# Phase-weighted starting priorities for the kernel's static list scheduler

A Trainium2 kernel in Tile, reviewed for correctness before it was run.

## The reference

~~~python
import numpy as np
import jax
import jax.numpy as jnp
def _softmax(x, axis=-1):
    return jax.nn.softmax(x, axis=axis)
def _gelu(x):
    return jax.nn.gelu(x, approximate=True)
def _silu(x):
    return jax.nn.silu(x)
def _sigmoid(x):
    return jax.nn.sigmoid(x)
def _layernorm(x, axis=-1, eps=1e-05):
    m = jnp.mean(x, axis=axis, keepdims=True)
    v = jnp.var(x, axis=axis, keepdims=True)
    return (x - m) / jnp.sqrt(v + eps)
def _scatter_add(tgt, idx, src, axis=0):
    return tgt.at[idx].add(src)
def _segment_sum(src, seg, n):
    return jax.ops.segment_sum(src, seg, n)
kernel_name = 'mk_macaron_d1_jaxref_r8_0ca6c4'
def setup_inputs(seed: int=0):
    np.random.seed(seed)
    _w = jnp.asarray
    def _L0_attn_setup():
        import jax, jax.numpy as jnp
        import numpy as np
        B, S, H = (8, 512, 128)
        WIN = 128
        TOPK = max(1, int(WIN * 0.25))
        EPS = 1e-05
        NEG_SLOPE = 0.01
        key = jax.random.key(seed)
        ks = jax.random.split(key, 8)
        w_scale = 1.0 / np.sqrt(H)
        return {'x': jax.random.normal(ks[0], (B, S, H), jnp.float32), 'Wq': jax.random.uniform(ks[1], (H, H), jnp.float32, -w_scale, w_scale), 'bq': jax.random.uniform(ks[2], (H,), jnp.float32, -w_scale, w_scale), 'Wk': jax.random.uniform(ks[3], (H, H), jnp.float32, -w_scale, w_scale), 'bk': jax.random.uniform(ks[4], (H,), jnp.float32, -w_scale, w_scale), 'Wv': jax.random.uniform(ks[5], (H, H), jnp.float32, -w_scale, w_scale), 'bv': jax.random.uniform(ks[6], (H,), jnp.float32, -w_scale, w_scale), 'gamma': jnp.ones((H,), jnp.float32), 'beta': jnp.zeros((H,), jnp.float32)}
    _L0_attn_in = _L0_attn_setup()
    def _L0_ffn_setup():
        import jax, jax.numpy as jnp
        import numpy as np
        LN_EPS = 1e-05
        def _swiglu(h, w_gate_up, w_down):
            gu = h @ w_gate_up.T
            gate, up = jnp.split(gu, 2, axis=-1)
            return jax.nn.silu(gate) * up @ w_down.T
        key = jax.random.key(seed)
        ks = jax.random.split(key, 6)
        d_model, d_ff, E = (128, 512, 8)
        shared_d_ff = d_ff // 4
        routed_d_ff = d_ff - shared_d_ff
        B, S = (4, 256)
        x = jax.random.normal(ks[0], (B, S, d_model), dtype=jnp.float32)
        ln_gamma = jnp.ones((d_model,), jnp.float32)
        ln_beta = jnp.zeros((d_model,), jnp.float32)
        router_w = jax.random.normal(ks[1], (E, d_model), jnp.float32) * 0.02
        gate_up_w = jax.random.normal(ks[2], (E, 2 * routed_d_ff, d_model), jnp.float32) * (1.0 / np.sqrt(d_model))
        down_w = jax.random.normal(ks[3], (E, d_model, routed_d_ff), jnp.float32) * (1.0 / np.sqrt(routed_d_ff))
        shared_gate_up_w = jax.random.normal(ks[4], (2 * shared_d_ff, d_model), jnp.float32) * (1.0 / np.sqrt(d_model))
        shared_down_w = jax.random.normal(ks[5], (d_model, shared_d_ff), jnp.float32) * (1.0 / np.sqrt(shared_d_ff))
        return dict(x=x, ln_gamma=ln_gamma, ln_beta=ln_beta, router_w=router_w, gate_up_w=gate_up_w, down_w=down_w, shared_gate_up_w=shared_gate_up_w, shared_down_w=shared_down_w)
    _L0_ffn_in = _L0_ffn_setup()
    _d = {'L0_attn_x': _L0_attn_in['x'], 'L0_attn_Wq': _L0_attn_in['Wq'], 'L0_attn_bq': _L0_attn_in['bq'], 'L0_attn_Wk': _L0_attn_in['Wk'], 'L0_attn_bk': _L0_attn_in['bk'], 'L0_attn_Wv': _L0_attn_in['Wv'], 'L0_attn_bv': _L0_attn_in['bv'], 'L0_attn_gamma': _L0_attn_in['gamma'], 'L0_attn_beta': _L0_attn_in['beta'], 'L0_ffn_ln_gamma': _L0_ffn_in['ln_gamma'], 'L0_ffn_ln_beta': _L0_ffn_in['ln_beta'], 'L0_ffn_router_w': _L0_ffn_in['router_w'], 'L0_ffn_gate_up_w': _L0_ffn_in['gate_up_w'], 'L0_ffn_down_w': _L0_ffn_in['down_w'], 'L0_ffn_shared_gate_up_w': _L0_ffn_in['shared_gate_up_w'], 'L0_ffn_shared_down_w': _L0_ffn_in['shared_down_w']}
    _x0 = _d['L0_attn_x']
    _d['L0_attn_x'] = jax.random.normal(jax.random.fold_in(jax.random.key(seed), 1), (8, 512, 128), dtype=_x0.dtype)
    del _x0
    return _d
def reference(L0_attn_x, L0_attn_Wq, L0_attn_bq, L0_attn_Wk, L0_attn_bk, L0_attn_Wv, L0_attn_bv, L0_attn_gamma, L0_attn_beta, L0_ffn_ln_gamma, L0_ffn_ln_beta, L0_ffn_router_w, L0_ffn_gate_up_w, L0_ffn_down_w, L0_ffn_shared_gate_up_w, L0_ffn_shared_down_w):
    def _L0_attn_ref(x, Wq, bq, Wk, bk, Wv, bv, gamma, beta):
        import jax, jax.numpy as jnp
        import numpy as np
        B, S, H = (8, 512, 128)
        WIN = 128
        TOPK = max(1, int(WIN * 0.25))
        EPS = 1e-05
        NEG_SLOPE = 0.01
        b, s, h = x.shape
        nw = s // WIN
        xw = x.reshape(b, nw, WIN, h)
        q = jnp.einsum('bnwh,oh->bnwo', xw, Wq) + bq
        k = jnp.einsum('bnwh,oh->bnwo', xw, Wk) + bk
        v = jnp.einsum('bnwh,oh->bnwo', xw, Wv) + bv
        scores = jnp.einsum('bnqh,bnkh->bnqk', q, k) / np.float32(np.sqrt(H))
        _, top_idx = jax.lax.top_k(scores, TOPK)
        mask = jnp.put_along_axis(jnp.zeros(scores.shape, bool), top_idx, True, axis=-1, inplace=False)
        masked = jnp.where(mask, scores, -jnp.inf)
        masked = masked - jnp.max(masked, axis=-1, keepdims=True)
        attn = jax.nn.softmax(masked, axis=-1)
        out = jnp.einsum('bnqk,bnkh->bnqh', attn, v).reshape(b, s, h)
        out = jnp.where(out >= 0, out, NEG_SLOPE * out)
        r = out + x
        mu = jnp.mean(r, axis=-1, keepdims=True)
        var = jnp.var(r, axis=-1, keepdims=True)
        return (r - mu) / jnp.sqrt(var + EPS) * gamma + beta
    def _L0_ffn_ref(x, ln_gamma, ln_beta, router_w, gate_up_w, down_w, shared_gate_up_w, shared_down_w):
        import jax, jax.numpy as jnp
        import numpy as np
        LN_EPS = 1e-05
        def _swiglu(h, w_gate_up, w_down):
            gu = h @ w_gate_up.T
            gate, up = jnp.split(gu, 2, axis=-1)
            return jax.nn.silu(gate) * up @ w_down.T
        B, S, D = x.shape
        E = router_w.shape[0]
        top_k = 2
        xt = x.reshape(-1, D)
        mu = jnp.mean(xt, axis=-1, keepdims=True)
        var = jnp.mean(jnp.square(xt - mu), axis=-1, keepdims=True)
        normed = (xt - mu) * jax.lax.rsqrt(var + LN_EPS) * ln_gamma + ln_beta
        logits = normed.astype(jnp.float32) @ router_w.T
        probs = jax.nn.softmax(logits, axis=-1)
        top_v, top_i = jax.lax.top_k(probs, top_k)
        gates = jax.nn.softmax(top_v, axis=-1)
        comb = jnp.sum(jax.nn.one_hot(top_i, E, dtype=gates.dtype) * gates[..., None], axis=1)
        out = jnp.zeros_like(normed)
        for e in range(E):
            y = _swiglu(normed, gate_up_w[e], down_w[e])
            out = out + comb[:, e, None] * y
        out = out + _swiglu(normed, shared_gate_up_w, shared_down_w)
        return out.reshape(B, S, D)
    x = L0_attn_x
    x = x + 0.5 * _L0_ffn_ref(_layernorm(x, axis=-1), L0_ffn_ln_gamma, L0_ffn_ln_beta, L0_ffn_router_w, L0_ffn_gate_up_w, L0_ffn_down_w, L0_ffn_shared_gate_up_w, L0_ffn_shared_down_w)
    x = x + _L0_attn_ref(_layernorm(x, axis=-1), L0_attn_Wq, L0_attn_bq, L0_attn_Wk, L0_attn_bk, L0_attn_Wv, L0_attn_bv, L0_attn_gamma, L0_attn_beta)
    x = x + 0.5 * _L0_ffn_ref(_layernorm(x, axis=-1), L0_ffn_ln_gamma, L0_ffn_ln_beta, L0_ffn_router_w, L0_ffn_gate_up_w, L0_ffn_down_w, L0_ffn_shared_gate_up_w, L0_ffn_shared_down_w)
    return x
_drawn_inputs = setup_inputs
def setup_inputs(seed=0):
    import zlib
    import numpy as np
    out = dict(_drawn_inputs(seed))
    spreads = {'L0_attn_gamma': (1.0, 0.2),
     'L0_attn_beta': (0.0, 0.1),
     'L0_ffn_ln_gamma': (1.0, 0.2),
     'L0_ffn_ln_beta': (0.0, 0.1)}
    factors = {'L0_attn_bq': 4.704, 'L0_attn_bk': 8.0}
    for name, (base, spread) in spreads.items():
        noise = np.random.default_rng([zlib.crc32(name.encode()), seed]).standard_normal(out[name].shape)
        drawn = base * np.exp(spread * noise) if base else spread * noise
        out[name] = jnp.asarray(drawn.astype(out[name].dtype))
    for name, factor in factors.items():
        out[name] = (out[name] * factor).astype(out[name].dtype)
    return out
~~~

## The kernel before

This version failed with a data race:

~~~text
PsumBankConflict: PSUM bank conflict (core 0): Activation READ(pTp_1_2381) and the earlier PE WRITE(y_0_1_1_2195) both use PSUM bank 1, partitions 0-31, and nothing orders them: the earlier instruction is PE instruction #672 and engine Activation is only synchronized with PE instructions through #664. Two engines may not access one 2048-byte PSUM bank within the same 32-partition quadrant at the same time, reads included and whether or not their bytes overlap (here partitions 0-127 on PE and 0-127 on Activation): the bank is one single-ported RAM per partition and the hardware does not arbitrate. On trn2 the NEFF runs to completion and NRT reports TRAINIUM_NC_ERROR_TYPE_PSUM_COLLISION (NRT_EXEC_COMPLETED_WITH_ERR, code 1004), a colliding read can return corrupted data and a colliding Activation or DVE write is mostly dropped; measured for every pairing of a PE write, an Activation read or write and a DVE read or write in one block, clean across quadrants and across banks. Order the two with a semaphore wait, or put them on different banks. (neuron-cc's scheduler fences such pairs, in a pass concourse does not run; Tile serializes the accesses to each PSUM bank.)
Prior Instruction I-2333 :  PE Matmult out=[dt.float32@y_0_1_1_2195_set+128:[[512, 128], [1, 128]]] in=[dt.float32@ew_79_set:R[PE_tmp_10231][[9216, 128], [1, 128]], dt.float32@hT_0_1_5_2308_set+256:[[384, 128], [1, 128]]] start_tensor_calc=False stop_tensor_calc=True tile_size=(128, 128) tile_position=(0, 0) 
[cut]
~~~

~~~python
from contextlib import ExitStack
import concourse.bass as bass
import concourse.tile as tile
from concourse import mybir
from concourse.masks import make_identity
from concourse._compat import with_exitstack
F32 = mybir.dt.float32
F16 = mybir.dt.float16
U32 = mybir.dt.uint32
I32 = mybir.dt.int32
AF = mybir.ActivationFunctionType
ALU = mybir.AluOpType
AX = mybir.AxisListType
P = 128
H = 128
NB = 8
W = 4
NE = 8
NF = 3
FF = NF * P
EW = 3 * FF
TOPK = 32
EPS = 1e-5
NEG_SLOPE = 0.01
TINY = 2.0**-126
TAKEN = -3.0e38
NG = 2
GB = NB // NG
GW = GB * W
GT = GW * P
NT = 2 * GT // P + NE - 1
NTP = (NT + 3) // 4 * 4
CH = 4
FIRST = (1, 1, 2)
LAST = 4
HANDOVER = {"PE": 0.25, "ACT": 0.2, "DVE": 0.2, "POOL": 0.25, "SP": 0.0}
OVERLAP = {"PE": 0.0, "ACT": 0.08, "DVE": 0.07, "POOL": 0.0, "SP": 0.0}
TABLE_LOAD = 1.28
PASSES = 8
class Buf:
    def __init__(self, pool, shape, tag, name, dtype=F32, kind=None):
        self.pool, self.shape, self.tag, self.name, self.dtype = pool, shape, tag, name, dtype
        self.kind = kind
        self.users = 0
        self.tile = None
    def __call__(self):
        if self.tile is None:
            self.tile = self.pool.tile(
                self.shape, self.dtype, tag=f"{self.tag}{self.slot}", name=self.name
            )
        return self.tile
class Op:
    def __init__(self, n, eng, us, fn, lat, table):
        self.n, self.eng, self.us, self.fn, self.table = n, eng, us, fn, table
        self.lat = lat
        self.preds, self.succs, self.bufs = {}, [], []
class Plan:
    def __init__(self, slots):
        self.slots = slots
        self.ops, self.writer, self.readers = [], {}, {}
        self.loaded = None
    def op(self, eng, us, fn, r=(), w=(), lat=None, table=None, hold=(), after=()):
        if lat is None:
            lat = us + HANDOVER[eng]
        o = Op(len(self.ops), eng, us, fn, lat, table)
        self.ops.append(o)
        for p in after:
            if p:
                o.preds[p] = p.us - OVERLAP[eng]
        def needs(p):
            if p is not o:
                near = p.eng == eng and p.lat <= p.us + HANDOVER[eng]
                o.preds[p] = p.us + 0.03 if near else p.lat
        for k in r:
            if k in self.writer:
                needs(self.writer[k])
            self.readers.setdefault(k, []).append(o)
        for k in w:
            if k in self.writer:
                needs(self.writer[k])
            for p in self.readers.pop(k, ()):
                needs(p)
            self.writer[k] = o
        for k in (*r, *w, *hold):
            b = k[0] if isinstance(k, tuple) else k
            if isinstance(b, Buf) and b not in o.bufs:
                o.bufs.append(b)
                b.users += 1
        return o
    def forward(self, urgency):
        ops = self.ops
        waiting = {o: len(o.preds) for o in ops}
        free = {}
        for tag, n in self.slots.items():
            free[tag] = [(0.0, i) for i in range(n)]
        left, last, taken = {}, {}, {}
        clock = dict.fromkeys(HANDOVER, 0.0)
        clock["POOL"] = 4.0
        table = None
        pending = {e: [] for e in HANDOVER}
        for o in ops:
            for b in o.bufs:
                left[b] = b.users
                last[b] = 0.0
            if not o.preds:
                o.ready = 0.0
                pending[o.eng].append(o)
        def tags(o):
            for b in o.bufs:
                if b not in taken:
                    yield b.tag
                    if b.kind:
                        yield b.kind
        def begin(o):
            t = o.ready
            need = {}
            for tag in tags(o):
                need[tag] = need.get(tag, 0) + 1
            for tag, n in need.items():
                if len(free[tag]) < n:
                    return None
                t = max(t, free[tag][n - 1][0])
            return t
        order = []
        while len(order) < len(ops):
            best = None
            for e, todo in pending.items():
                at, cands = None, []
                for o in todo:
                    t = begin(o)
                    if t is None:
                        continue
                    t = max(t, clock[e])
                    if at is None or t < at - 1e-9:
                        at, cands = t, [o]
                    elif t <= at + 1e-9:
                        cands.append(o)
                if cands and (best is None or at < best[0]):
                    best = at, cands
            if not best:
                for e, todo in pending.items():
                    for o in todo[:40]:
                        print("STUCK", e, [b.name for b in o.bufs], [t for t in tags(o) if not free[t]], file=__import__("sys").stderr)
            assert best, "every operation waits for a buffer"
            at, cands = best
            o = min(
                cands,
                key=lambda o: urgency[o.n]
                + (2.0 if o.table and table and o.table != table else 0.0),
            )
            pending[o.eng].remove(o)
            us = o.us
            o.start = at
            if o.table and o.table != table:
                table = o.table
                o.start += TABLE_LOAD
            clock[o.eng] = o.start + us - OVERLAP[o.eng]
            for b in o.bufs:
                if b not in taken:
                    t, b.slot = free[b.tag].pop(0)
                    taken[b] = b.slot
                    if b.kind:
                        free[b.kind].pop(0)
                last[b] = max(last[b], o.start + o.lat)
                left[b] -= 1
                if not left[b]:
                    for tag in (b.tag, b.kind):
                        if tag:
                            free[tag].append((last[b], b.slot))
                            free[tag].sort()
            order.append(o)
            for q in o.succs:
                waiting[q] -= 1
                if not waiting[q]:
                    q.ready = max(p.start + d for p, d in q.preds.items())
                    pending[q.eng].append(q)
        return order, max(o.start + o.lat for o in ops)
    def backward(self, end):
        clock = dict.fromkeys(HANDOVER, end)
        late = {}
        for o in sorted(self.ops, key=lambda o: -(o.start + o.lat)):
            t = end - o.lat
            for q in o.succs:
                t = min(t, late[q.n] - q.preds[o])
            t = min(t, clock[o.eng] - o.us + OVERLAP[o.eng])
            clock[o.eng] = t
            late[o.n] = t
        return late
    def emit(self):
        for o in self.ops:
            for p in o.preds:
                p.succs.append(o)
        urgency = {}
        for o in reversed(self.ops):
            urgency[o.n] = -max([q.preds[o] - urgency[q.n] for q in o.succs], default=o.lat)
        best = None
        for _ in range(PASSES):
            order, us = self.forward(urgency)
            if best is None or us < best[0]:
                best = us, order, urgency
            urgency = self.backward(us)
        self.us = []
        order, us = self.forward(best[2])
        for o in order:
            o.fn()
        return us
@with_exitstack
def kernel_body(
    ctx: ExitStack,
    tc: tile.TileContext,
    x: bass.AP,
    wqkvT: bass.AP,
    bqk: bass.AP,
    bv: bass.AP,
    attn_gamma: bass.AP,
    attn_beta: bass.AP,
    ffn_gb: bass.AP,
    router_wT: bass.AP,
    expert_w: bass.AP,
    sh_gate_upT: bass.AP,
    sh_downT: bass.AP,
    out: bass.AP,
):
    nc = tc.nc
    x_t = x.rearrange("b (w p) h -> b p w h", p=P)
    out_t = out.rearrange("b (w p) h -> b p w h", p=P)
    const = ctx.enter_context(tc.tile_pool(name="const", bufs=1))
    sb = ctx.enter_context(tc.tile_pool(name="sb", bufs=1))
    ps = ctx.enter_context(tc.tile_pool(name="ps", bufs=1, space=bass.MemoryType.PSUM))
    dram = ctx.enter_context(tc.tile_pool(name="dram", bufs=1, space=bass.MemoryType.DRAM))
    plan = Plan(
        {
            "n1": GB, "nT": 2 * GB,
            "h": GB, "a0": GB, "a1": GB, "a2": GB, "v": GB, "sc": GB,
            "ss": 2, "us": 2,
            **{t: 8 for t in ("st", "mv", "ve", "rstd", "nb", "am8", "nm", "rs")},
            "s": 3, "hT": 3, "xg": 4, "xT": 3, "yb": 3, "yg": 3, "lanes": 4,
            **{t: 2 for t in ("lgs", "gates", "src", "off", "dst")},
            **{
                t: 1
                for t in (
                    "mx", "sm", "m0", "m1", "i0", "pr", "eq", "o0", "o1", "th", "own", "cmp",
                    "cnt", "tiles", "upto", "end", "base", "at", "posf", "pos", "lo", "hi",
                    "hot", "signed", "whose", "ex", "second", "nobody",
                )
            },
            "ps": 8, "ps_gu": 3, "ps_t": 1, "ps_y": 1, "ps_m": 3,
        }
    )
    def pe(us, fn, r, w, **k):
        return plan.op("PE", us, fn, r, w, **k)
    def act(us, fn, r, w, **k):
        return plan.op("ACT", us, fn, r, w, **k)
    def dve(us, fn, r, w, **k):
        return plan.op("DVE", us, fn, r, w, **k)
    def pool(us, fn, r, w, **k):
        def run():
            last_put.clear()
            fn()
        return plan.op("POOL", us, run, r, w, **k)
    def load(us, out, src, r, w, lat, **k):
        return plan.op("SP", us, lambda: nc.sync.dma_start(out(), src()), r, w, lat=lat, **k)
    def buf(shape, tag, name, dtype=F32):
        return Buf(sb, shape, tag, name, dtype)
    def bank(kind, name):
        return Buf(ps, [P, W, P], "ps", name, kind=f"ps_{kind}")
    last_put = []
    apart = const.tile([1, 1], F32, tag="apart", name="apart")
    def fixed(shape, name):
        t = const.tile(shape, F32, tag=name, name=name)
        return lambda: t
    xs = [const.tile([P, W, H], F32, tag=f"x{b}", name=f"x_{b}") for b in range(NB)]
    gb_, rwT_ = fixed([P, 2], "gb"), fixed([P, NE], "rwT")
    gus_, dns_ = fixed([P, 2, P], "gu_sh"), fixed([P, H], "dn_sh")
    ew_ = fixed([P, NE * EW], "ew")
    wqkv_, bqk_ = fixed([P, 3, H], "wqkv"), fixed([P, 2], "bqk_sb")
    bv_, ga_, be_ = (fixed([P, 1, H], t) for t in ("bv_sb", "ga_sb", "be_sb"))
    gb, rwT, gus, dns, ew, wqkv, bqk_sb, bv_sb, ga_sb, be_sb = (
        t() for t in (gb_, rwT_, gus_, dns_, ew_, wqkv_, bqk_, bv_, ga_, be_)
    )
    def load_x(b):
        load(0.55, lambda: xs[b], lambda: x_t[b], (), [("x", b)], lat=3.3 + 0.5 * b)
    for b in range(GB):
        load_x(b)
    load(0.5, gb_, lambda: ffn_gb, (), ["gb"], lat=3.0)
    load(0.5, rwT_, lambda: router_wT, (), ["rwT"], lat=3.0)
    load(0.5, gus_, lambda: sh_gate_upT.rearrange("h (c f) -> h c f", f=P), (), ["gus"], lat=4.0)
    load(0.5, dns_, lambda: sh_downT, (), ["dns"], lat=4.0)
    for b in range(GB, NB):
        load_x(b)
    def load_rest(after):
        for e in range(NE):
            load(
                0.7, lambda e=e: ew[:, e * EW : (e + 1) * EW], lambda e=e: expert_w[e],
                (), [("ew", e)], lat=10.0, after=after,
            )
        for us, to, src, key in (
            (0.7, wqkv_, lambda: wqkvT.rearrange("t h o -> h t o"), "wqkv"),
            (0.7, bqk_, lambda: bqk, "bqk"),
            (0.7, bv_, lambda: bv.to_broadcast([P, H]), "bv"),
            (0.7, ga_, lambda: attn_gamma.to_broadcast([P, H]), "ga"),
            (0.7, be_, lambda: attn_beta.to_broadcast([P, H]), "be"),
        ):
            to = to if key in ("wqkv", "bqk") else (lambda to=to: to()[:, 0, :])
            load(us, to, src, (), [key], lat=10.0, after=after)
    all_ew = [("ew", e) for e in range(NE)]
    ident = const.tile([P, P], F32, tag="ident", name="ident")
    make_identity(nc, ident)
    mhalf = const.tile([P, GW], F32, tag="mhalf", name="mhalf")
    nc.gpsimd.memset(mhalf, -0.5)
    ones = const.tile([P, P], F32, tag="ones", name="ones")
    nc.gpsimd.memset(ones, 1.0)
    before = const.tile([P, P], F32, tag="before", name="before")
    nc.gpsimd.memset(before, 1.0)
    nc.gpsimd.affine_select(
        before, before, [[1, P]], ALU.is_gt, 0.0, base=0, channel_multiplier=-1
    )
    tri = const.tile([P, NE, NE], F32, tag="tri", name="tri")
    nc.gpsimd.memset(tri, 1.0)
    nc.gpsimd.affine_select(
        tri, tri, [[1, NE], [-1, NE]], ALU.is_ge, 0.0, base=0, channel_multiplier=0
    )
    zero = const.tile([1, H], F32, tag="zero", name="zero")
    nc.gpsimd.memset(zero, 0.0)
    def iota(name, shape, pattern, base=0, channel_multiplier=0, dtype=F32):
        t = const.tile(shape, dtype, tag=name, name=name)
        nc.gpsimd.iota(
            t, pattern, base=base, channel_multiplier=channel_multiplier,
            allow_small_or_imprecise_dtypes=True,
        )
        return t
    rev8 = iota("rev8", [P, 1, NE], [[0, 1], [-1, NE]], base=NE)
    lane = iota("lane", [P, 1, P], [[0, 1], [1, P]])
    tno = iota("tno", [P, 1, NTP], [[0, 1], [1, NTP]])
    fills = iota("fills", [P, 1, GW], [[0, 1], [P, GW]])
    toks = const.tile([P, 2, GW, 1], F16, tag="toks", name="toks")
    for k in range(2):
        sign = 1 - 2 * k
        nc.gpsimd.iota(
            toks[:, k], [[sign * P, GW], [0, 1]], base=sign, channel_multiplier=sign,
            allow_small_or_imprecise_dtypes=True,
        )
    spare = iota("spare", [P, NTP], [[P, NTP]], base=1 + 2 * GT, channel_multiplier=1)
    PAD = GW // 2
    csum = []
    for i in range(2):
        t = const.tile([P, PAD + GW, NE], F32, tag=f"cs{i}", name=f"csum_{i}")
        nc.gpsimd.memset(t[:, 0:PAD, :], 0.0)
        csum.append(t)
    def stats(src, r, name):
        st, mv = buf([P, W, 6], "st", f"st{name}"), buf([P, W, 2], "mv", f"mv{name}")
        def bn():
            for w in range(W):
                nc.vector.bn_stats(st()[:, w, :], src()[:, w, :])
        def aggr():
            for w in range(W):
                nc.vector.bn_aggr(mv()[:, w, :], st()[:, w, :])
        dve(0.87, bn, r, [st])
        dve(0.36, aggr, [st], [mv])
        return mv
    def scales(mv, name, factor=1.0, eps=EPS):
        ve, rstd = buf([P, W], "ve", f"ve{name}"), buf([P, W], "rstd", f"rstd{name}")
        pool(
            0.25,
            lambda: nc.gpsimd.tensor_scalar(ve(), mv()[:, :, 1], factor, eps, ALU.mult, ALU.add),
            [mv], [ve], hold=[rstd],
        )
        pool(
            1.05, lambda: nc.gpsimd.tensor_tensor(rstd(), ve(), mhalf[:, 0:W], ALU.pow),
            [ve], [rstd],
        )
        return rstd
    def shifts(mv, rstd, name):
        nb = buf([P, W], "nb", f"nb{name}")
        dve(
            0.16,
            lambda: nc.vector.scalar_tensor_tensor(
                nb(), mv()[:, :, 0], -1.0, rstd(), ALU.mult, ALU.mult
            ),
            [mv, rstd], [nb],
        )
        return nb
    def normalize(dst, src, r, mv, rstd):
        def run():
            for w in range(W):
                nc.vector.tensor_scalar(
                    dst()[:, w, :], src()[:, w, :], mv()[:, w, 0:1], rstd()[:, w : w + 1],
                    ALU.subtract, ALU.mult,
                )
        dve(1.1, run, [*r, mv, rstd], [dst])
    def normalize_act(dst, src, r, rstd, nb):
        def run():
            for w in range(W):
                nc.scalar.activation(
                    dst()[:, w, :], src()[:, w, :], AF.Identity,
                    bias=nb()[:, w : w + 1], scale=rstd()[:, w : w + 1],
                )
        act(1.65, run, [*r, rstd, nb], [dst])
    def transposed(src, r, name, n=W, hold=()):
        tp = bank("m", name)
        def run():
            for w in range(n):
                nc.tensor.transpose(tp()[:, w, :], src()[:, w, :], ident)
        pe(0.11 * n, run, r, [tp], hold=hold)
        return tp
    routed = {}
    class Routing:
        pass
    def begin(key, g):
        r = routed[key, g] = Routing()
        r.rows = dram.tile([1 + GT, H], F32, tag=f"n{key}{g}", name=f"rows_{key}_{g}")
        r.ys = dram.tile([1 + 2 * GT + NTP * P, H], F32, tag=f"y{key}{g}", name=f"ys_{key}_{g}")
        load(0.3, lambda: r.rows[0:1, :], lambda: zero, (), [("rows", key, g, -1)], lat=3.0)
        r.lgs = buf([P, GW, NE], "lgs", f"lgs_{key}_{g}")
        r.nT = {}
    def norm(key, b, on_act=True):
        g, i = divmod(b, GB)
        r = routed[key, g]
        nm = f"_{key}_{b}"
        xb, xk = (lambda: xs[b]), [("x", b)]
        mv = stats(xb, xk, nm)
        rstd = scales(mv, nm, 1.0 + EPS, EPS * EPS)
        n = buf([P, W, H], "n1", f"n1_{key}_{b}")
        if on_act:
            normalize_act(n, xb, xk, rstd, shifts(mv, rstd, nm))
        else:
            normalize(n, xb, xk, mv, rstd)
        rows_t = r.rows[1 : 1 + GT, :].rearrange("(b w p) h -> b p w h", p=P, w=W)
        wr = load(0.6, lambda: rows_t[i], n, [n], [("rows", key, g, i)], lat=2.9)
        nT = r.nT[b] = buf([P, W, P], "nT", f"nT_{key}_{b}")
        tp = transposed(n, [n], f"nTp_{key}_{b}", hold=[nT])
        act(
            0.77,
            lambda: nc.scalar.activation(
                nT(), tp(), AF.Identity, bias=gb[:, 1:2], scale=gb[:, 0:1]
            ),
            [tp, "gb"], [nT],
        )
        lg = bank("m", f"lg_{key}_{b}")
        def logits():
            for w in range(W):
                nc.tensor.matmul(lg()[:, w, 0:NE], nT()[:, w, :], rwT, start=True, stop=True)
        pe(1.06, logits, [nT, "rwT"], [lg])
        dve(
            0.19,
            lambda: nc.vector.tensor_copy(r.lgs()[:, i * W : (i + 1) * W, :], lg()[:, :, 0:NE]),
            [lg], [(r.lgs, i)],
        )
        return wr
    def shared(key, b, early=False):
        nT = routed[key, b // GB].nT[b]
        pg, pu, ysh = (bank("m", f"{t}_{key}_{b}") for t in ("pgs", "pus", "ysh"))
        s = buf([P, W, P], "ss", f"ss_{key}_{b}")
        mm = nc.tensor.matmul
        u = buf([P, W, P], "us", f"us_{key}_{b}") if early else s
        up = pe(0.85, lambda: mm(pg(), gus[:, 0, :], nT(), start=True, stop=True),
                [nT, "gus"], [pg], hold=[s, u])
        act(0.6, lambda: nc.scalar.activation(s(), pg(), AF.Silu), [pg], [s], table="silu")
        pe(0.85, lambda: mm(pu(), gus[:, 1, :], nT(), start=True, stop=True),
           [nT, "gus"], [pu], after=[up])
        if early:
            act(0.58, lambda: nc.scalar.copy(u(), pu()), [pu], [u])
            pool(1.3, lambda: nc.gpsimd.tensor_tensor(s(), u(), s(), ALU.mult), [u, s], [s])
        else:
            dve(0.69, lambda: nc.vector.tensor_tensor(s(), pu(), s(), ALU.mult), [pu, s], [s])
        def down():
            for w in range(W):
                mm(ysh()[:, w, :], s()[:, w, :], dns, start=True, stop=True)
        pe(0.88, down, [s, "dns"], [ysh])
        xk = ("x", b)
        if early:
            act(0.58, lambda: nc.scalar.copy(u(), ysh()), [ysh], [u])
            pool(1.3, lambda: nc.gpsimd.tensor_tensor(xs[b], u(), xs[b], ALU.add), [u, xk], [xk])
        else:
            dve(0.69, lambda: nc.vector.tensor_tensor(xs[b], ysh(), xs[b], ALU.add), [ysh, xk], [xk])
    def route(key, g):
        r = routed[key, g]
        full = [P, GW, NE]
        ve = nc.vector
        def t(tag, shape, dtype=F32):
            return buf(shape, tag, f"{tag}_{key}_{g}", dtype)
        lgs, alls = r.lgs, [(r.lgs, i) for i in range(GB)]
        mx, sm, m0, m1, i0, th = (t(n, [P, GW, 1]) for n in ("mx", "sm", "m0", "m1", "i0", "th"))
        pr, eq, o0, o1, own = (t(n, full) for n in ("pr", "eq", "o0", "o1", "own"))
        B = 0.29
        dve(B, lambda: ve.tensor_reduce(mx()[:, :, 0], lgs(), AX.X, ALU.max), alls, [mx],
            after=before_[3:4])
        dve(B, lambda: ve.tensor_tensor(pr(), lgs(), mx().to_broadcast(full), ALU.subtract),
            [*alls, mx], [pr])
        act(0.29, lambda: nc.scalar.activation(pr(), pr(), AF.Exp), [pr], [pr], table="exp")
        dve(B, lambda: ve.tensor_reduce(sm()[:, :, 0], pr(), AX.X, ALU.add), [pr], [sm])
        dve(0.25, lambda: ve.reciprocal(sm(), sm()), [sm], [sm])
        dve(B, lambda: ve.tensor_tensor(pr(), pr(), sm().to_broadcast(full), ALU.mult),
            [pr, sm], [pr])
        dve(B, lambda: ve.scalar_tensor_tensor(pr(), pr(), TINY, pr(), ALU.is_ge, ALU.mult),
            [pr], [pr])
        def first(o, m):
            dve(B, lambda: ve.tensor_reduce(m()[:, :, 0], pr(), AX.X, ALU.max), [pr], [m])
            dve(B, lambda: ve.tensor_tensor(eq(), pr(), m().to_broadcast(full), ALU.is_equal),
                [pr, m], [eq])
            dve(B, lambda: ve.tensor_tensor(eq(), eq(), rev8.to_broadcast(full), ALU.mult),
                [eq], [eq])
            dve(B, lambda: ve.tensor_reduce(i0()[:, :, 0], eq(), AX.X, ALU.max), [eq], [i0])
            dve(B, lambda: ve.tensor_tensor(
                o(), rev8.to_broadcast(full), i0().to_broadcast(full), ALU.is_equal), [i0], [o])
        first(o0, m0)
        dve(B, lambda: ve.scalar_tensor_tensor(pr(), o0(), -4.0, pr(), ALU.mult, ALU.add),
            [o0, pr], [pr])
        first(o1, m1)
        gates = r.gates = t("gates", [P, 2, GW])
        dve(0.17, lambda: ve.tensor_tensor(th(), m0(), m1(), ALU.subtract), [m0, m1], [th])
        act(0.2, lambda: nc.scalar.activation(th(), th(), AF.Tanh, scale=0.5), [th], [th])
        for k in range(2):
            c = 0.25 - 0.5 * k
            dve(0.17, lambda k=k, c=c: ve.tensor_scalar(
                gates()[:, k, :], th()[:, :, 0], c, 0.25, ALU.mult, ALU.add), [th], [(gates, k)])
        dve(B, lambda: ve.tensor_tensor(own(), o0(), o1(), ALU.add), [o0, o1], [own])
        dve(0.23, lambda: ve.tensor_copy(csum[0][:, PAD:, :], own()), [own], ["cs0"])
        step, i = 1, 0
        while step < GW:
            a, c = csum[i], csum[1 - i]
            dve(B, lambda a=a, c=c, step=step: ve.tensor_tensor(
                c[:, PAD:, :], a[:, PAD:, :], a[:, PAD - step : PAD + GW - step, :], ALU.add),
                [f"cs{i}"], [f"cs{1 - i}"])
            step, i = step * 2, 1 - i
        a = csum[i]
        rankb = bank("m", f"rank_{key}_{g}")
        def rank():
            v = rankb().rearrange("p a b -> p (a b)")[:, 0 : (GW + 1) * NE]
            return v.rearrange("p (w e) -> p w e", e=NE)
        def count():
            nc.tensor.matmul(rank(), ones, a[:, PAD - 1 :, :], start=True, stop=False)
            nc.tensor.matmul(rank()[:, 0:GW, :], before, own(), start=False, stop=True)
        pe(0.7, count, [f"cs{i}", own], [rankb])
        cmp, cnt = t("cmp", [P, NE, GW]), t("cnt", [P, NE, 1])
        tiles, upto = t("tiles", [P, 1, NE]), t("upto", [P, NE, NE])
        end, base = t("end", [P, 1, NE]), t("base", [P, 1, NE])
        dve(0.17, lambda: ve.tensor_copy(cnt()[:, :, 0], rank()[:, GW, :]), [rankb], [cnt])
        dve(B, lambda: ve.tensor_tensor(
            cmp(), cnt().to_broadcast([P, NE, GW]), fills.to_broadcast([P, NE, GW]), ALU.is_gt),
            [cnt], [cmp])
        dve(B, lambda: ve.tensor_reduce(tiles()[:, 0, :], cmp(), AX.X, ALU.add), [cmp], [tiles])
        dve(0.22, lambda: ve.tensor_tensor(
            upto(), tri, tiles().to_broadcast([P, NE, NE]), ALU.mult), [tiles], [upto])
        dve(0.22, lambda: ve.tensor_reduce(end()[:, 0, :], upto(), AX.X, ALU.add), [upto], [end])
        dve(0.17, lambda: ve.tensor_tensor(base(), end(), tiles(), ALU.subtract),
            [end, tiles], [base])
        dve(0.17, lambda: ve.tensor_scalar(base(), base(), float(P), None, ALU.mult),
            [base], [base])
        at, posf = t("at", full), t("posf", [P, 2, GW])
        dve(B, lambda: ve.tensor_tensor(
            at(), rank()[:, 0:GW, :], base().to_broadcast(full), ALU.add), [rankb, base], [at])
        for k, o in ((0, o0), (1, o1)):
            dve(B, lambda o=o: ve.tensor_tensor(eq(), o(), at(), ALU.mult), [o, at], [eq])
            dve(B, lambda k=k: ve.tensor_reduce(posf()[:, k, :], eq(), AX.X, ALU.add),
                [eq], [(posf, k)])
        pos, lo, hi = (t(n, [P, 2 * GW, 1], U32) for n in ("pos", "lo", "hi"))
        dve(0.18, lambda: ve.tensor_copy(pos()[:, :, 0], posf().rearrange("p k w -> p (k w)")),
            [(posf, 0), (posf, 1)], [pos])
        dve(0.18, lambda: ve.tensor_scalar(lo(), pos(), P - 1, None, ALU.bitwise_and),
            [pos], [lo])
        dve(0.18, lambda: ve.tensor_scalar(hi(), pos(), 7, None, ALU.logical_shift_right),
            [pos], [hi])
        hot = t("hot", [P, 2 * GW, NTP], F16)
        dve(1.5, lambda: ve.tensor_tensor(
            hot(), tno.to_broadcast([P, 2 * GW, NTP]), hi().to_broadcast([P, 2 * GW, NTP]),
            ALU.is_equal), [hi], [(hot, 0), (hot, 1)])
        for k in range(2):
            def place(k=k):
                h = hot()[:, k * GW : (k + 1) * GW, :]
                ve.tensor_tensor(h, h, toks[:, k].to_broadcast([P, GW, NTP]), ALU.mult)
            dve(0.82, place, [(hot, k)], [(hot, k)])
        invb = bank("m", f"inv_{key}_{g}")
        def inv():
            return invb().rearrange("p a b -> p (a b)")[:, 0:NTP]
        part = 8
        for q in range(0, 2 * GW, part):
            lanes = buf([P, part, P], "lanes", f"lanes_{key}_{g}_{q}", F16)
            def spread(q=q, lanes=lanes):
                ve.tensor_tensor(
                    lanes(), lane.to_broadcast([P, part, P]),
                    lo()[:, q : q + part, :].to_broadcast([P, part, P]), ALU.is_equal,
                )
            def gather(q=q, lanes=lanes):
                for j in range(part):
                    i = q + j
                    nc.tensor.matmul(
                        inv(), lanes()[:, j, :], hot()[:, i, :],
                        start=(i == 0), stop=(i == 2 * GW - 1),
                    )
            dve(1.2, spread, [lo], [lanes])
            pe(0.35, gather, [lanes, (hot, q // GW)], [invb])
        signed, second, nobody, ex = (t(n, [P, NTP]) for n in ("signed", "second", "nobody", "ex"))
        src, dst = r.src, r.dst = t("src", [P, NTP], U32), t("dst", [P, NTP], U32)
        off = r.off = t("off", [P, NTP], I32)
        dve(0.2, lambda: ve.tensor_copy(signed(), inv()), [invb], [signed])
        dve(0.2, lambda: ve.scalar_tensor_tensor(
            src(), signed(), -1.0, signed(), ALU.mult, ALU.max), [signed], [src])
        whose = t("whose", [P, NTP, NE])
        dve(0.48, lambda: ve.tensor_tensor(
            whose(), end().to_broadcast([P, NTP, NE]),
            tno.rearrange("p o t -> p t o").to_broadcast([P, NTP, NE]), ALU.is_le),
            [end], [whose])
        dve(0.49, lambda: ve.tensor_reduce(ex(), whose(), AX.X, ALU.add), [whose], [ex])
        dve(0.18, lambda: ve.tensor_scalar(
            off(), ex(), float(NE - 1), float(EW), ALU.min, ALU.mult), [ex], [off])
        dve(0.18, lambda: ve.tensor_scalar(
            second(), signed(), 0.0, float(GT), ALU.is_lt, ALU.mult), [signed], [second])
        dve(0.2, lambda: ve.tensor_tensor(second(), second(), src(), ALU.add),
            [second, src], [second])
        dve(0.2, lambda: ve.scalar_tensor_tensor(
            nobody(), signed(), 0.0, spare, ALU.is_equal, ALU.mult), [signed], [nobody])
        before_[3] = dve(0.2, lambda: ve.tensor_tensor(dst(), second(), nobody(), ALU.add),
                         [second, nobody], [dst])
    before_ = [None] * 5
    def experts(key, g):
        r, nm = routed[key, g], f"{key}_{g}"
        group = f"ys_{nm}"
        rows = [("rows", key, g, i) for i in range(-1, GB)]
        sizes = list(FIRST) if (key, g) == (0, 0) else []
        while sum(sizes) < NT:
            sizes.append(min(CH, NT - sum(sizes)))
        offs = {}
        for c, n in enumerate(sizes):
            t0 = sum(sizes[:c])
            xg = buf([P, CH, H], "xg", f"xg_{nm}_{c}")
            xT = buf([P, CH, P], "xT", f"xT_{nm}_{c}")
            y = bank("y", f"y_{nm}_{c}")
            yb = buf([P, CH, H], "yb", f"yb_{nm}_{c}")
            alone = t0 + n > NT - LAST
            for j in range(n):
                def fetch(t=t0 + j, j=j, xg=xg):
                    nc.gpsimd.indirect_dma_start(
                        xg()[:, j, :], None, r.rows,
                        bass.IndirectOffsetOnAxis(ap=r.src()[:, t : t + 1], axis=0),
                    )
                before_[2] = pool(1.28, fetch, [r.src, *rows], [(xg, j)], lat=3.6,
                                  after=before_[2:3])
            tp = bank("m", f"xTp_{nm}_{c}")
            def turn(t0=t0, n=n, xg=xg, tp=tp):
                for w in range(n):
                    nc.tensor.transpose(tp()[:, w, :], xg()[:, w, :], ident)
                _, vals = nc.values_load_multi_w_load_instructions(
                    r.off()[0:1, t0 : t0 + n], engines=[mybir.EngineType.PE],
                    min_val=0, max_val=(NE - 1) * EW,
                    skip_runtime_bounds_check_because="clamped to the last expert's offset",
                )
                for j in range(n):
                    offs[t0 + j] = vals[j]
            pe(0.11 * n, turn, [*((xg, j) for j in range(n)), r.off], [tp], hold=[xT])
            act(
                0.25 + 0.13 * n,
                lambda n=n, xT=xT, tp=tp: nc.scalar.activation(
                    xT()[:, 0:n, :], tp()[:, 0:n, :], AF.Identity,
                    bias=gb[:, 1:2], scale=gb[:, 0:1],
                ),
                [tp, "gb"], [xT],
            )
            for j in range(n):
                tile_(r, nm, group, t0 + j, j, n, alone, xT, y, yb, offs)
    def tile_(r, nm, group, t, j, n, alone, xT, y, yb, offs):
        pg, pu, tp = bank("gu", f"pg_{nm}_{t}"), bank("gu", f"pu_{nm}_{t}"), bank("t", f"hTp_{nm}_{t}")
        s, hT = buf([P, NF, P], "s", f"s_{nm}_{t}"), buf([P, NF, P], "hT", f"hT_{nm}_{t}")
        def flat(b):
            return b().rearrange("p f t -> p (f t)")[:, 0:FF]
        def up(p, c):
            nc.tensor.matmul(
                flat(p), xT()[:, j, :], ew[:, bass.ds(offs[t] + c * FF, FF)],
                start=True, stop=True,
            )
        gate = pe(0.65, lambda: up(pg, 0), [xT, r.off, *all_ew], [pg], hold=[s],
                  after=before_[0:1])
        act(0.49, lambda: nc.scalar.activation(flat(s), flat(pg), AF.Silu), [pg], [s], table="silu")
        before_[0] = pe(0.65, lambda: up(pu, 1), [xT, r.off, *all_ew], [pu], after=[gate])
        dve(0.56, lambda: nc.vector.tensor_tensor(flat(s), flat(pu), flat(s), ALU.mult), [pu, s], [s])
        def flip():
            for f in range(NF):
                nc.tensor.transpose(tp()[:, f, :], s()[:, f, :], ident)
        pe(0.33, flip, [s], [tp], hold=[hT])
        act(0.48, lambda: nc.scalar.copy(flat(hT), flat(tp)), [tp], [hT])
        def down():
            for f in range(NF):
                nc.tensor.matmul(
                    y()[:, j, :], hT()[:, f, :], ew[:, bass.ds(offs[t] + 2 * FF + f * H, H)],
                    start=(f == 0), stop=(f == NF - 1),
                )
        before_[1] = pe(0.67, down, [hT, r.off, *all_ew], [(y, j)], after=before_[1:2])
        if alone:
            a, b = j, j + 1
        elif j == n - 1:
            a, b = 0, n
        else:
            return
        act(
            0.15 + 0.11 * (b - a), lambda: nc.scalar.copy(yb()[:, a:b, :], y()[:, a:b, :]),
            [(y, i) for i in range(a, b)], [(yb, i) for i in range(a, b)],
        )
        for i in range(a, b):
            def put(t=t - j + i, i=i):
                if last_put:
                    nc.gpsimd.memset(apart, 0.0)
                last_put.append(t)
                ins = nc.gpsimd.indirect_dma_start(
                    r.ys, bass.IndirectOffsetOnAxis(ap=r.dst()[:, t : t + 1], axis=0),
                    yb()[:, i, :], None,
                ).ins
                tc.declare_no_dep(ins, group=group, reason="rows of other tokens")
                tc.add_to_no_dep_group(group, ins)
            plan.op("POOL", 1.33, put, [(yb, i), r.dst], [(group, t - j + i)], lat=3.4)
    def fetch_back(key, b):
        g, i = divmod(b, GB)
        r = routed[key, g]
        yg = buf([P, 2, W, H], "yg", f"yg_{key}_{b}")
        ys_t = r.ys[1 : 1 + 2 * GT, :].rearrange("(k b w p) h -> b k p w h", k=2, p=P, w=W)
        written = [(f"ys_{key}_{g}", t) for t in range(NT)]
        for k in range(2):
            load(0.6, lambda k=k: yg()[:, k], lambda k=k: ys_t[i, k], written, [(yg, k)], lat=4.0)
        return yg
    def combine(key, b, yg):
        g, i = divmod(b, GB)
        gates = routed[key, g].gates
        xk = ("x", b)
        for k in range(2):
            def run(k=k):
                for w in range(W):
                    q = i * W + w
                    nc.vector.scalar_tensor_tensor(
                        xs[b][:, w, :], yg()[:, k, w, :], gates()[:, k, q : q + 1], xs[b][:, w, :],
                        ALU.mult, ALU.add,
                    )
            dve(1.38, run, [(yg, k), (gates, k), xk], [xk])
    def attention(b):
        xk = ("x", b)
        ve, mm = nc.vector, nc.tensor.matmul
        h = buf([P, W, H], "h", f"ha_{b}")
        mv = stats(lambda: xs[b], [xk], f"_a_{b}")
        rstd = scales(mv, f"_a_{b}")
        normalize_act(h, lambda: xs[b], [xk], rstd, shifts(mv, rstd, f"_a_{b}"))
        pool(1.27, lambda: nc.gpsimd.tensor_tensor(
            xs[b], xs[b], be_sb.to_broadcast([P, W, H]), ALU.add), [xk, "be"], [xk])
        hT = buf([P, W, P], "a0", f"haT_{b}")
        tp = transposed(h, [h], f"hTp_{b}", hold=[hT])
        act(0.58, lambda: nc.scalar.copy(hT(), tp()), [tp], [hT])
        qk = []
        for i, c in enumerate("qk"):
            pq, t = bank("m", f"p{c}_{b}"), buf([P, W, P], f"a{i + 1}", f"{c}T_{b}")
            pe(0.85, lambda pq=pq, i=i: mm(pq(), wqkv[:, i, :], hT(), start=True, stop=True),
               [hT, "wqkv"], [pq], hold=[t])
            act(0.68, lambda pq=pq, i=i, t=t: nc.scalar.activation(
                t(), pq(), AF.Identity, bias=bqk_sb[:, i : i + 1]), [pq, "bqk"], [t])
            qk.append(t)
        v, pv = buf([P, W, H], "v", f"v_{b}"), bank("m", f"pv_{b}")
        def values():
            for w in range(W):
                mm(pv()[:, w, :], hT()[:, w, :], wqkv[:, 2, :], start=True, stop=True)
        pe(0.9, values, [hT, "wqkv"], [pv], hold=[v])
        dve(0.69, lambda: ve.tensor_tensor(v(), pv(), bv_sb.to_broadcast([P, W, H]), ALU.add),
            [pv, "bv"], [v])
        sc, psc = buf([P, W, P], "sc", f"sc_{b}"), bank("m", f"psc_{b}")
        def scores():
            for w in range(W):
                mm(psc()[:, w, :], qk[0]()[:, w, :], qk[1]()[:, w, :], start=True, stop=True)
        pe(0.88, scores, qk, [psc], hold=[sc])
        act(0.58, lambda: nc.scalar.activation(sc(), psc(), AF.Copy, scale=float(H) ** -0.5),
            [psc], [sc])
        tk, nm = buf([P, W, P], "a0", f"tk_{b}"), buf([P, W], "nm", f"nm_{b}")
        src = sc
        for r in range(TOPK // 8):
            m8 = buf([P, W, 8], "am8", f"am8_{b}_{r}")
            def largest(src=src, m8=m8):
                for w in range(W):
                    ve.max(m8()[:, w, :], src()[:, w, :])
            def take(src=src, m8=m8):
                for w in range(W):
                    ve.match_replace(tk()[:, w, :], m8()[:, w, :], src()[:, w, :], TAKEN)
            dve(0.87, largest, [src], [m8])
            if r == 0:
                dve(0.17, lambda m8=m8: ve.tensor_scalar(
                    nm(), m8()[:, :, 0], -1.0, None, ALU.mult), [m8], [nm])
            dve(1.08, take, [src, m8], [tk])
            src = tk
        def exps():
            for w in range(W):
                nc.scalar.activation(sc()[:, w, :], sc()[:, w, :], AF.Exp, bias=nm()[:, w : w + 1])
        act(1.3, exps, [sc, nm], [sc], table="exp")
        rs = buf([P, W, 1], "rs", f"rs_{b}")
        dve(0.69, lambda: ve.scalar_tensor_tensor(
            sc(), tk(), TAKEN, sc(), ALU.is_equal, ALU.mult), [tk, sc], [sc])
        def sums():
            ve.tensor_reduce(rs()[:, :, 0], sc(), AX.X, ALU.add)
            ve.reciprocal(rs(), rs())
        dve(0.88, sums, [sc], [rs])
        pT = buf([P, W, P], "a1", f"pT_{b}")
        tp = transposed(sc, [sc], f"pTp_{b}", hold=[pT])
        act(0.6, lambda: nc.scalar.copy(pT(), tp()), [tp], [pT])
        po, o = bank("m", f"po_{b}"), buf([P, W, H], "a2", f"o_{b}")
        def mix():
            for w in range(W):
                mm(po()[:, w, :], pT()[:, w, :], v()[:, w, :], start=True, stop=True)
        pe(0.88, mix, [pT, v], [po], hold=[o])
        def scaled():
            for w in range(W):
                nc.scalar.activation(o()[:, w, :], po()[:, w, :], AF.Copy, scale=rs()[:, w, :])
        act(1.25, scaled, [po, rs], [o])
        dve(0.68, lambda: ve.scalar_tensor_tensor(o(), o(), NEG_SLOPE, o(), ALU.mult, ALU.max),
            [o], [o])
        pool(1.37, lambda: nc.gpsimd.tensor_tensor(o(), o(), h(), ALU.add), [o, h], [o])
        mv = stats(o, [o], f"_o_{b}")
        rstd = scales(mv, f"_o_{b}")
        normalize_act(o, o, [o], rstd, shifts(mv, rstd, f"_o_{b}"))
        pool(1.27, lambda: nc.gpsimd.tensor_tensor(
            o(), o(), ga_sb.to_broadcast([P, W, H]), ALU.mult), [o, "ga"], [o])
        dve(0.69, lambda: ve.tensor_tensor(xs[b], xs[b], o(), ALU.add), [xk, o], [xk])
    def write(b):
        load(0.6, lambda: out_t[b], lambda: xs[b], [("x", b)], [("out", b)], lat=3.0)
    def blocks(g):
        return range(g * GB, (g + 1) * GB)
    for g in range(NG):
        begin(0, g)
    pool(0.55, lambda: nc.gpsimd.tensor_scalar(dns, dns, 0.5, None, ALU.mult), ["dns"], ["dns"])
    rows = [norm(0, b, b % 2 == 1) for b in blocks(0)]
    load_rest(rows)
    for g in range(NG):
        if g:
            for b in blocks(g):
                norm(0, b)
        for b in blocks(g):
            shared(0, b, early=g == 0)
        route(0, g)
    for g in range(NG):
        experts(0, g)
    for g in range(NG):
        begin(1, g)
        for b in blocks(g):
            combine(0, b, fetch_back(0, b))
            attention(b)
            norm(1, b)
        route(1, g)
        for b in blocks(g):
            shared(1, b)
        experts(1, g)
        for b in blocks(g):
            combine(1, b, fetch_back(1, b))
            write(b)
    with tc.manual_schedule():
        us = plan.emit()
    print("PLAN", us, len(plan.ops))
def kernel(**inputs):
    import numpy as np
    import concourse.bacc as bacc
    from concourse.bass_utils import run_bass_kernel_spmd
    a = {k: np.asarray(v) for k, v in inputs.items()}
    down = a["L0_ffn_down_w"].transpose(0, 2, 1).reshape(NE, NF, P, H).transpose(0, 2, 1, 3)
    arrays = {
        "x": a["L0_attn_x"],
        "wqkvT": np.stack([a["L0_attn_Wq"].T, a["L0_attn_Wk"].T, a["L0_attn_Wv"].T]),
        "bqk": np.stack([a["L0_attn_bq"], a["L0_attn_bk"]], axis=1),
        "bv": a["L0_attn_bv"][None],
        "attn_gamma": a["L0_attn_gamma"][None],
        "attn_beta": a["L0_attn_beta"][None],
        "ffn_gb": np.stack([a["L0_ffn_ln_gamma"], a["L0_ffn_ln_beta"]], axis=1),
        "router_wT": a["L0_ffn_router_w"].T,
        "expert_w": np.concatenate(
            [a["L0_ffn_gate_up_w"].transpose(0, 2, 1), down.reshape(NE, P, NF * H)], axis=2
        ),
        "sh_gate_upT": a["L0_ffn_shared_gate_up_w"].T,
        "sh_downT": a["L0_ffn_shared_down_w"].T,
    }
    arrays = {f"in_{k}": np.ascontiguousarray(v) for k, v in arrays.items()}
    nc = bacc.Bacc("TRN2", target_bir_lowering=False, num_devices=1)
    args = [
        nc.dram_tensor(k, v.shape, mybir.dt.from_np(v.dtype), kind="ExternalInput").ap()
        for k, v in arrays.items()
    ]
    out = nc.dram_tensor("out_x", a["L0_attn_x"].shape, F32, kind="ExternalOutput").ap()
    with tile.TileContext(nc) as tc:
        kernel_body(tc, *args, out)
    r = run_bass_kernel_spmd(nc, [arrays], core_ids=[0])
    return r.results[0]["out_x"]
~~~

## The change

The kernel is emitted from a list scheduler that models engine times and buffer slots. This version gives every operation a phase number, set per section of the network through the table `PH`, and adds `1e4 * o.phase` to the first pass's urgencies. The first forward pass then prefers whole sections in a chosen order, such as group 0's attention ahead of group 1's experts. Later passes refine from there, and the fastest plan found is emitted.

~~~diff
--- before.py
+++ after.py
@@ -36,8 +36,9 @@
 HANDOVER = {"PE": 0.25, "ACT": 0.2, "DVE": 0.2, "POOL": 0.25, "SP": 0.0}
 OVERLAP = {"PE": 0.0, "ACT": 0.08, "DVE": 0.07, "POOL": 0.0, "SP": 0.0}
 TABLE_LOAD = 1.28
 PASSES = 8
+PH = (1, 1, 2, 1, 1, 3, 2, 4, 6, 6, 5, 6, 6, 7)
 class Buf:
     def __init__(self, pool, shape, tag, name, dtype=F32, kind=None):
         self.pool, self.shape, self.tag, self.name, self.dtype = pool, shape, tag, name, dtype
         self.kind = kind
@@ -57,13 +58,14 @@
 class Plan:
     def __init__(self, slots):
         self.slots = slots
         self.ops, self.writer, self.readers = [], {}, {}
-        self.loaded = None
+        self.phase = 0
     def op(self, eng, us, fn, r=(), w=(), lat=None, table=None, hold=(), after=()):
         if lat is None:
             lat = us + HANDOVER[eng]
         o = Op(len(self.ops), eng, us, fn, lat, table)
+        o.phase = self.phase
         self.ops.append(o)
         for p in after:
             if p:
                 o.preds[p] = p.us - OVERLAP[eng]
@@ -192,8 +194,10 @@
                 p.succs.append(o)
         urgency = {}
         for o in reversed(self.ops):
             urgency[o.n] = -max([q.preds[o] - urgency[q.n] for q in o.succs], default=o.lat)
+        for o in self.ops:
+            urgency[o.n] += 1e4 * o.phase
         best = None
         for _ in range(PASSES):
             order, us = self.forward(urgency)
             if best is None or us < best[0]:
@@ -819,27 +823,37 @@
         begin(0, g)
     pool(0.55, lambda: nc.gpsimd.tensor_scalar(dns, dns, 0.5, None, ALU.mult), ["dns"], ["dns"])
     rows = [norm(0, b, b % 2 == 1) for b in blocks(0)]
     load_rest(rows)
+    def phase(n):
+        plan.phase = n
     for g in range(NG):
         if g:
+            phase(PH[0])
             for b in blocks(g):
                 norm(0, b)
+        phase(PH[1 + g])
         for b in blocks(g):
             shared(0, b, early=g == 0)
+        phase(PH[3] * g)
         route(0, g)
     for g in range(NG):
+        phase(PH[4 + g])
         experts(0, g)
     for g in range(NG):
         begin(1, g)
+        phase(PH[6 + g])
         for b in blocks(g):
             combine(0, b, fetch_back(0, b))
             attention(b)
             norm(1, b)
         route(1, g)
+        phase(PH[8 + g])
         for b in blocks(g):
             shared(1, b)
+        phase(PH[10 + g])
         experts(1, g)
+        phase(PH[12 + g])
         for b in blocks(g):
             combine(1, b, fetch_back(1, b))
             write(b)
     with tc.manual_schedule():
~~~

## The check

The check is the build for the chip, then a run in the instruction-level simulator with its race detector on. The run must end, and the outputs must be finite and agree with the reference within bounds. The ways it can end:

A. it passes
B. a data race: two accesses to the same memory (SBUF, PSUM or DRAM) that nothing orders, a PSUM bank conflict among them
C. a semaphore race: a wait that different increments can meet, or an increment or clear that is not ordered with a wait and can change what the wait sees
D. deadlock or hang: instructions wait on each other for ever, whether the build finds the cycle, the simulator stops, or the run times out
E. NaN or inf turns up in an output or on the way
F. wrong values: finite, but they differ from the reference by more than the check allows
G. a read of memory that was never written or still holds another tile's data, or an access out of bounds
H. the build refuses the kernel: no space, an operand or instruction that the hardware rules do not allow, or a check of the builder such as low-precision accumulation
I. the chip stops the program with an error

## The review, before the run

**What the change does.** `o.phase` only enters the initial `urgency`, which breaks ties among operations that can start at the same modelled time. Predecessors, slot lists and operation bodies are unchanged. The change reshuffles the order but adds no dependency and removes none, so the earlier conflict goes away only if it came purely from the order.

**Could the plan double-book a bank?** No.
- A slot leaves `free["ps"]` once and returns only when `left[b]` reaches 0. The kinds add up to 3+1+1+3 = 8, one 2 KiB bank each.
- `y` is counted by each of its `down` ops plus each ACT copy.
- If `pTp_1` had followed `y_0_1_1` correctly in bank 1, ACT would already have passed the copy of `y` and be synchronised beyond PE #672. The message says #664, so ACT read `pTp_1` while `y_0_1_1` was still open.

**Least trusted place: `attention`.** It contains `tp = transposed(h, [h], f"hTp_{b}", hold=[hT])` followed by `act(0.58, lambda: nc.scalar.copy(hT(), tp()), [tp], [hT])`. Further down, the same local is rebound: `tp = transposed(sc, [sc], f"pTp_{b}", hold=[pT])`.
- The lambdas run only in `plan.emit()`, after `attention` has returned, and the first one has no `tp=tp` default. It therefore reads `pTp_b`, not `hTp_b`.
- The plan's key list was evaluated eagerly and still names `hTp_b`, so the planner believes the order is right.
- Tile sees a read of a tile that has not been written. No earlier write of that tile exists to wait for, and its slot is taken only at the later transposes. The copy runs on ACT without waiting for PE, on a bank that belongs to whatever the plan keeps there at that moment.
- This fits the old report: `pTp_1` has id 2381, soon after the `y` write I-2333, and the ACT read is unsynchronised.

The lambda is untouched by the change. aside, all eight blocks have it, and each copy reads a bank that can be in use for another buffer, such as `pg`, `pu`, `hTp`, `y` or another transpose. `PH[6]=2` against `PH[5]=3` still lets group 0's attention overlap group 1's experts, so PE keeps writing banks meanwhile. The PSUM page of the Trainium skill says that two engines on one bank and quadrant collide even on disjoint columns, reads included. PE becomes ordered after the bad read at the latest once it runs the q/k matmuls on `hT`. Before that, an unordered PE write or DVE access to the bank is likely in at least one block.

**Alternatives.** If the first such read meets a bank whose users are all ordered before it, the simulator could instead refuse it because the bytes belong to an earlier tile. If nothing fired, q, k and v would come from unrelated data and the output would be wrong.

**Checked and found safe.**
- Other deferred closures: `src`, `m8`, `pq`, `t`, `k`, `q`, `lanes`, `xg` and `xT` are bound by default arguments, or are locals never rebound. `mv` and `rstd` are passed as parameters.
- Single-slot routing tags: `after=before_[3:4]` serialises the routes.
- Expert buffers: gates, downs and fetches are chained through `before_[0]`, `before_[1]` and `before_[2]`.
- `nT` has 8 slots against at most 4+4 live. `lgs`, `gates`, `src` and `dst` have 2, freed before the third group.
- A stall over `a0` and `v` would need group 1's attention to overtake group 0's, but group 1 waits for all of its expert rows.
- Shapes and numerics are unchanged by this edit.
- Scatter rows are distinct: padding goes to `spare` rows, so the no-dependency group is sound.

Chances: A 2%, B 73%, C 1%, D 2%, E 2%, F 3%, G 15%, H 2%, I 0%.

Forecast: B

## The result

The version failed with a data race.

~~~text
PsumBankConflict: PSUM bank conflict (core 0): PE WRITE(hTp_1_2335) and the earlier Activation READ(pTp_0_2352) both use PSUM bank 3, partitions 0-31, and nothing orders them: the earlier instruction is Activation instruction #194 and engine PE is only synchronized with Activation instructions through #182. Two engines may not access one 2048-byte PSUM bank within the same 32-partition quadrant at the same time, reads included and whether or not their bytes overlap (here partitions 0-127 on Activation and 0-127 on PE): the bank is one single-ported RAM per partition and the hardware does not arbitrate. On trn2 the NEFF runs to completion and NRT reports TRAINIUM_NC_ERROR_TYPE_PSUM_COLLISION (NRT_EXEC_COMPLETED_WITH_ERR, code 1004), a colliding read can return corrupted data and a colliding Activation or DVE write is mostly dropped; measured for every pairing of a PE write, an Activation read or write and a DVE read or write in one block, clean across quadrants and across banks. Order the two with a semaphore wait, or put them on different banks. (neuron-cc's scheduler fences such pairs, in a pass concourse does not run; Tile serializes the accesses to each PSUM bank.)
Prior Instruction I-2353 : ACT TensorCopy out=[dt.float32@haT_0_2351_set:[[512, 128], [1, 512]]] in=[dt.float32@pTp_0_2352_set:[[512, 128], [1, 512]]]  update:S[Activation_49]++1
Current Instruction I-2336 :  PE Matmult wait:S[Activation_49]>=182 out=[dt.float32@hTp_1_2335_set:[[512, 128], [1, 128]]] in=[dt.float32@ident_85_set:[[128, 128], [1, 128]], dt.float32@ha_1_2313_set:[[512, 128], [1, 128]]] start_tensor_calc=True stop_tensor_calc=True is_transpose=True tile_size=(128, 128) tile_position=(0, 0)  update:S[PE_49]++1
~~~

## The repair

A later version passed the same check. Against the failing version:

~~~diff
--- before.py
+++ after.py
@@ -744,7 +744,7 @@
             xs[b], xs[b], be_sb.to_broadcast([P, W, H]), ALU.add), [xk, "be"], [xk])
         hT = buf([P, W, P], "a0", f"haT_{b}")
         tp = transposed(h, [h], f"hTp_{b}", hold=[hT])
-        act(0.58, lambda: nc.scalar.copy(hT(), tp()), [tp], [hT])
+        act(0.58, lambda tp=tp: nc.scalar.copy(hT(), tp()), [tp], [hT])
         qk = []
         for i, c in enumerate("qk"):
             pq, t = bank("m", f"p{c}_{b}"), buf([P, W, P], f"a{i + 1}", f"{c}T_{b}")
~~~

## Why

**The fault.** In `attention` the name `tp` is bound twice. It is first `tp = transposed(h, [h], f"hTp_{b}", hold=[hT])`, and further down `tp = transposed(sc, [sc], f"pTp_{b}", hold=[pT])`. Between them stands `act(0.58, lambda: nc.scalar.copy(hT(), tp()), [tp], [hT])`.

That lambda is only stored. It runs in `plan.emit()`, through `o.fn()`, after `attention(b)` has returned. By then `tp` means `pTp_b`. The key list `[tp]` was evaluated at once and still names `hTp_b`. The planner therefore orders a copy of `hTp_b`, and the emitted instruction reads `pTp_b`.

**How the message comes about.**
1. The last `forward` call gives every `Buf` its slot before any `fn` runs. `pTp_0` therefore already has the slot planned for its later life. `Buf.__call__` makes its tile under the tag `f"{self.tag}{self.slot}"`.
2. In the plan that slot is used earlier by `hTp_1`. The tool puts both tiles on PSUM bank 3.
3. The `haT_0` copy is emitted. The tool prints it: `I-2353 : ACT TensorCopy out=[dt.float32@haT_0_2351_set` with input `pTp_0_2352_set`. The names carry b=0.
4. `pTp_0` has no write before this read, so there is no producer on PE for ACT to wait for. The copy is also never tied to the transposes of `hTp_0`, whose data it should read.
5. I-2336 transposes `ha_1` into `hTp_1`. Its wait is `S[Activation_49]>=182`, and the stray read is Activation #194, 12 instructions later. By its number I-2336 was emitted before I-2353, yet in the simulator the ACT read came first. Nothing orders the two on bank 3.

**The earlier version.** It holds the same lambda, and its message also names an Activation read of a `pTp` tile, `pTp_1_2381`, then on bank 1 against `y_0_1_1_2195`. The reading instruction is cut from that text, so the same cause is inferred there. The phase weights changed the order, and with it the pair that met. They did not touch the fault.

**The repair.** `lambda tp=tp:` binds the first transpose's buffer when the lambda is made. The copy then reads `hTp_b`, which agrees with its key list. Tile sees a read after the transposes that wrote the tile. The first access to `pTp_b` becomes its own transposes, after the planned release of the slot.

This is a cure. No wait or exemption was added by hand, the wrong operand is gone, and the repaired version passed the value comparison as well. It is the only line changed. `PH`, `plan.phase` and the `1e4 * o.phase` term stayed; they chose the order in which the pair met, not the wrong operand.

**Not settled.** Whether the old order with this one repair passes is not run. How far the failing version would have gone without the race detector, to a stale read or to wrong values, is not run. Which ACT instruction #182 is, the output does not say.

## On a chip

Yes. The PSUM page of the Trainium skill says that a PE write and a ScalarE read overlapping on one bank and quadrant raise `PSUM_COLLISION` (status 1004) and that the colliding read mostly returns wrong data. Even with no overlap in time, the code makes `haT` a copy of the wrong tile, so the q, k and v built from it would be wrong; neither was run on a chip.

## The review in hindsight

The review named the cause and the letter. The deciding step was to compare when the lambda runs with when its key list is evaluated: "The lambdas run only in `plan.emit()`, after `attention` has returned, and the first one has no `tp=tp` default." From there it followed that the copy reads `pTp_b` with no wait on PE, which is the instruction the tool printed.

It also used the old message well. It showed that a correct reuse of bank 1 would have put ACT beyond PE #672, so the reported read could not be the planned one that follows a correct reuse of that slot.

Its emphasis was on another partner. It stressed that `PH[6]=2` against `PH[5]=3` lets attention overlap group 1's experts. The pair that fired was two attention blocks, the copy for b=0 and the transposes for b=1. The review had listed "another transpose" among the possible owners of the bank, so the forecast did not depend on this.

## What to carry to other kernels

Where operations are stored as closures and run later, look in each function for a local that is bound again after a lambda has captured it, and bind it with a default argument. Check that the buffers an operation declares to its scheduler are the ones its body touches, because the plan and the emitted instruction can disagree. When a change only reorders work, ask whether the reported access should exist at all: here the order changed, the conflict moved to another bank and pair, and a one-name fix in the operation's body cured it.
